# A change to a kernel

A Trainium2 kernel in raw Bass. Each change is traced through the code before it is run; then its result is given, and at the end why.

## The inputs

From the reference program:

~~~python
kernel_name = 'mk_flamingo_gated_d2_seqx_r4_91c05a'
~~~

The reference program's inputs, by name, type and shape:

~~~text
x: float32 [16, 256, 256]
ctx_1024: float32 [16, 256, 256]
g_xattn: float32 [2]
g_ffn: float32 [2]
L0_xattn_W_q: float32 [256, 1024]
L0_xattn_W_k: float32 [256, 64]
L0_xattn_W_v: float32 [256, 64]
L0_xattn_W_o: float32 [1024, 256]
L0_ffn_U1: float32 [256, 64]
L0_ffn_V1: float32 [64, 1024]
L0_ffn_b1: float32 [1024]
L0_ffn_U2: float32 [1024, 64]
L0_ffn_V2: float32 [64, 256]
L0_ffn_b2: float32 [256]
L1_xattn_Wq: float32 [256, 256]
L1_xattn_bq: float32 [256]
L1_xattn_Wk: float32 [256, 256]
L1_xattn_bk: float32 [256]
L1_xattn_Wv: float32 [256, 256]
L1_xattn_bv: float32 [256]
L1_ffn_w_gate: float32 [1024, 256]
L1_ffn_w_up: float32 [1024, 256]
L1_ffn_w_down: float32 [256, 1024]
~~~

## The kernel

This version passes the check below. Parts that the changes do not touch are left out, as marked.

~~~python
from contextlib import ExitStack
import concourse.bass as bass
from concourse import mybir
F32 = mybir.dt.float32
F32R = mybir.dt.float32r
BF16 = mybir.dt.bfloat16
ALU = mybir.AluOpType
ACT = mybir.ActivationFunctionType
AXX = mybir.AxisListType.X
P = 128
LN_EPS = 1e-5
CLIP = 1e-5
MASKED = -1e30
ROUND = 1.5 * 2.0**23
CREDIT = 64
def nth(n):
    return n + CREDIT
def flamingo(nc, x, ctx, g_xattn, g_ffn, Wq0, Wk0, Wv0, Wo0, U1, V1, b1, U2, V2, b2,
             Wq1, bq1, Wk1, bk1, Wv1, bv1, Wg, Wu, Wd, out):
    NB, SEQ, D = x.shape
    DK = Wk0.shape[1]
    PAIRS = Wq0.shape[1] // (2 * DK)
    FF = V1.shape[1]
    TB = SEQ // P
    KD = D // P
    KF = FF // P
    NT = NB * TB
    assert (SEQ, D, DK, PAIRS) == (256, 256, 64, 8) and NB % 2 == 0
    with ExitStack() as whole:
        def sb(name, shape, dt=F32, scope=whole):
            return scope.enter_context(nc.sbuf_tensor(name, shape, dt))
        def sem(name):
            return whole.enter_context(nc.semaphore(name))
        bank = [whole.enter_context(nc.psum_tensor(f"bank{i}", [P, 512], F32)) for i in range(8)]
        x_all = sb("x_all", [P, NT, D])
        ident = sb("ident", [P, P])
# ... lines 37 to 40 left out
        pool_goes, dve_goes, sp_goes = sem("pool_goes"), sem("dve_goes"), sem("sp_goes")
        def counted(name):
            s = sem(name)
            credits.append(s)
            return s
        R = U1.shape[1]
        w_high, w_low = sem("w_high"), sem("w_low")
        wo_low = sem("wo_low")
# ... lines 49 to 78 left out
        def tiles(c, j=0, n=CT):
            return x_all[:, bass.ds(c * CT + j, n), :]
        def chunk_stats(dve, c):
            dve.wait_ge(n_xn, nth(c))
            for t in range(CT):
                dve.bn_stats(fst6[:, t, :], x_all[:, c * CT + t, :])
            dve.drain()
            for t in range(CT):
                i = dve.bn_aggr(fmv[:, t, :], fst6[:, t, :])
            i.then_inc(n_stats, 1)
        def chunk_root(pool, c):
            pool.wait_ge(n_stats, nth(c + 1))
            pool.sem_inc(pool_goes, 1)
            pool.tensor_scalar(fve[:, :], fmv[:, :, 1], LN_EPS, 1.0, ALU.add, ALU.mult).then_inc(n_eps, 1)
            pool.wait_ge(n_eps, nth(c + 1))
            pool.tensor_tensor(frs[:, :], fve[:, :], half[:, 0:CT], ALU.pow).then_inc(n_rstd, 1)
        def chunk_normalise(dve, c):
            dve.wait_ge(n_rstd, nth(c + 1))
            dve.wait_ge(f_xT, nth(c))
            for t in range(CT):
                i = dve.tensor_scalar(fxn[:, t, :], x_all[:, c * CT + t, :], fmv[:, t, 0:1], frs[:, t:t + 1],
                                      ALU.subtract, ALU.mult)
            i.then_inc(n_xn, 1)
# ... lines 102 to 116 left out
        def batch_normalise(pool, b):
            x_b = x_all[:, bass.ds(b * TB, TB), :]
            pool.wait_ge(m_stats, nth(b + 1))
            pool.sem_inc(pool_goes, 1)
            pool.tensor_scalar(mve[:, :], mmv[:, :, 1], LN_EPS, 1.0, ALU.add, ALU.mult).then_inc(m_eps, 1)
            pool.wait_ge(m_eps, nth(b + 1))
            pool.tensor_tensor(mrs[:, :], mve[:, :], half[:, 0:TB], ALU.pow).then_inc(m_rstd, 1)
            pool.tensor_tensor(mxc[:, :, :], x_b, mmv[:, :, 0:1].to_broadcast([P, TB, D]), ALU.subtract).then_inc(m_xc, 1)
# ... lines 125 to 127 left out
            pool.sem_inc(pool_goes, 1)
            pool.tensor_tensor(mxn[:, :, :], mxc[:, :, :], mrs[:, :].unsqueeze(2).to_broadcast([P, TB, D]),
                               ALU.mult).then_inc(m_xn, 1)
            pool.tensor_tensor(x_b, x_b, gbv[:, :].unsqueeze(1).to_broadcast([P, TB, D]),
                               ALU.add).then_inc(m_bias, 1)
        p1 = ExitStack()
        WqH, WqL = (sb(n, [P, KD, 2 * DK * PAIRS], F32R, p1) for n in ("WqH", "WqL"))
        WoH, WoL = (sb(n, [P, PAIRS, D], F32R, p1) for n in ("WoH", "WoL"))
        WkvH, WkvL = (sb(n, [P, KD, 2 * DK], F32R, p1) for n in ("WkvH", "WkvL"))
        mask = sb("mask", [P, 2 * P], F32, p1)
# ... lines 138 to 149 left out
        WKV, WQ, WO, SECOND, THIRD = 0, 1, 2, 3, 6
        def high_part(act, i):
            src, high, low, landed, n = splits[i]
            act.wait_ge(landed, n)
            act.activation(high, src, ACT.Copy).then_inc(w_high, 1)
        def low_part(eng, i):
            src, high, low, landed, n = splits[i]
            eng.wait_ge(w_high, i + 1)
            eng.tensor_tensor(low, src, high.bitcast(F32), ALU.subtract).then_inc(wo_low if i == WO else w_low, 1)
        x_in = [sem("x_in0"), sem("x_in1")]
        ctx_in = [sem("ctx_in0"), sem("ctx_in1")]
        stats_done, var_eps, rstd_done, xc_done, xn_done = (counted(n) for n in (
            "stats_done", "var_eps", "rstd_done", "xc_done", "xn_done"))
        xT_mm, xT_high, xT_low = counted("xT_mm"), counted("xT_high"), counted("xT_low")
        cT_mm, cT_high, cT_low = counted("cT_mm"), counted("cT_high"), counted("cT_low")
        kv_mm, kv_done, v_mm, v_done = (counted(n) for n in ("kv_mm", "kv_done", "v_mm", "v_done"))
# ... lines 166 to 171 stand in the diff
        first_credits = list(credits)
        credits.clear()
        n_stats, n_eps, n_rstd, n_xn, n_bias = (counted(n) for n in ("n_stats", "n_eps", "n_rstd", "n_xn", "n_bias"))
        f_xT, f_xTH, f_xTL = counted("f_xT"), counted("f_xTH"), counted("f_xTL")
        f_p, f_pH, f_pL = counted("f_p"), counted("f_pH"), counted("f_pL")
        f_h, f_gelu, f_q, f_qH, f_qL = (counted(n) for n in ("f_h", "f_gelu", "f_q", "f_qH", "f_qL"))
        f_v, f_res = counted("f_v"), counted("f_res")
        m_stats, m_eps, m_rstd, m_xc, m_xn, m_bias = (counted(n) for n in (
            "m_stats", "m_eps", "m_rstd", "m_xc", "m_xn", "m_bias"))
        a_xT, a_xTH, a_xTL, a_cT, a_cTH, a_cTL = (counted(n) for n in ("a_xT", "a_xTH", "a_xTL", "a_cT", "a_cTH", "a_cTL"))
        a_k, a_kH, a_kL, a_q, a_qH, a_qL, a_v, a_vb = (counted(n) for n in ("a_k", "a_kH", "a_kL", "a_q", "a_qH", "a_qL", "a_v", "a_vb"))
        a_s, a_max, a_bias, a_exp, a_inv, a_pT, a_pTs, a_o, a_res = (counted(n) for n in (
# ... lines 184 to 187 left out
        z_stats, z_eps, z_rstd, z_xn, z_max, z_dq, z_qa, z_qb = (counted(n) for n in (
            "z_stats", "z_eps", "z_rstd", "z_xn", "z_max", "z_dq", "z_qa", "z_qb"))
        z_dq0, z_deq, z_h2, z_nm, z_rd = (counted(n) for n in ("z_dq0", "z_deq", "z_h2", "z_nm", "z_rd"))
        z_zd = counted("z_zd")
        z_xT, z_xTs, z_g, z_u, z_silu, z_h, z_hmax, z_hdq = (counted(n) for n in (
            "z_xT", "z_xTs", "z_g", "z_u", "z_silu", "z_h", "z_hmax", "z_hdq"))
        z_ha, z_hb, z_hT, z_hTs, z_d, z_res = (counted(n) for n in ("z_ha", "z_hb", "z_hT", "z_hTs", "z_d", "z_res"))
# ... lines 195 to 197 left out
        ctx_sb = sb("ctx_sb", [P, 2, TB, D], F32, p1)
        xc, xn = sb("xc", [P, TB, D], F32, p1), sb("xn", [P, TB, D], F32, p1)
# ... lines 200 to 203 left out
        xTH, xTL = (sb(n, [P, 2, KD, SEQ], F32R, p1) for n in ("xTH", "xTL"))
        cTH, cTL = (sb(n, [P, KD, SEQ], F32R, p1) for n in ("cTH", "cTL"))
        k_sb = sb("k_sb", [P, 2, SEQ], F32, p1)
        vT_sb = sb("vT_sb", [P, SEQ], F32, p1)
        v_sb = sb("v_sb", [P, 2, TB * DK], F32, p1)
        q_sb = sb("q_sb", [P, 2, SEQ], F32, p1)
        negmax = sb("negmax", [P, 8, TB], F32, p1)
        rowsum = sb("rowsum", [P, 8, TB], F32, p1)
        rowinv = sb("rowinv", [P, 8, TB], F32, p1)
        BLK = 3 * P
# ... lines 214 to 237 stand in the diff
                def load(b, par):
                    if not isinstance(b, int) or b >= 2:
                        sp.wait_ge(stats_done, nth(b - 1))
                        sp.wait_ge(cT_mm, nth(b - 1))
                    sp.dma_start(x_all[:, bass.ds(b * TB, TB), :],
                                 x[bass.ds(b, 1), :, :].rearrange("a (t p) d -> p (a t) d", p=P)).then_inc(x_in[par], 16)
                    sp.dma_start(ctx_sb[:, par, :, :],
                                 ctx[bass.ds(b, 1), :, :].rearrange("a (t p) d -> p (a t) d", p=P)).then_inc(ctx_in[par], 16)
                for n, w in ((0, Wk0), (1, Wv0)):
                    sp.dma_start(WkvR[:, :, n * DK:(n + 1) * DK], wq_view(w)).then_inc(w_in[0], 16)
# ... lines 248 to 267 left out
                sp.wait_ge(wo_low, 1)
                for i, w in enumerate((Wg, Wu, Wd)):
# ... lines 270 to 273 left out
            def _(pool):
                def root(b):
                    pool.wait_ge(stats_done, nth(b + 1))
                    pool.sem_inc(pool_goes, 1)
                    pool.tensor_scalar(vare[:, :], meanvar[:, :, 1], LN_EPS, 1.0, ALU.add, ALU.mult).then_inc(var_eps, 1)
                    pool.wait_ge(var_eps, nth(b + 1))
                    pool.tensor_tensor(rstd[:, :], vare[:, :], half[:, 0:TB], ALU.pow).then_inc(rstd_done, 1)
                def layernorm(b):
                    pool.wait_ge(rstd_done, nth(b + 1))
                    pool.wait_ge(xT_mm, nth(b))
                    pool.sem_inc(pool_goes, 1)
                    pool.tensor_tensor(xc[:, :, :], x_all[:, bass.ds(b * TB, TB), :],
                                       meanvar[:, :, 0:1].to_broadcast([P, TB, D]), ALU.subtract).then_inc(xc_done, 1)
# ... lines 287 to 308 stand in the diff
                pool.wait_ge(const_done, 3)
                pool.affine_select(out=ident[:, :], in_=ident[:, :], compare_op=ALU.not_equal, fill=1.0,
                                   base=0, pattern=[[-1, P]], channel_multiplier=1).then_inc(const_done, 1)
                pool.affine_select(out=mask[:, P:2 * P], in_=mask[:, P:2 * P], compare_op=ALU.is_ge, fill=MASKED,
                                   base=0, pattern=[[-1, P]], channel_multiplier=1).then_inc(const_done, 1)
                pool.wait_ge(const_done, CONSTS)
                for s in first_credits:
                    pool.sem_inc(s, CREDIT)
                root(0)
                layernorm(0)
                pool.tensor_copy(ident16[:, :], ident[:, :]).then_inc(const_bf16, 1)
                low_part(pool, WO)
                loop(pool, step)
                for s in later_credits:
                    pool.sem_inc(s, CREDIT)
# ... lines 324 to 326 left out
                pool.tensor_scalar(gb2[:, :], gb2[:, :], gates[:, 2:3], 1.0, ALU.mult, ALU.mult)
                pool.wait_ge(w3_in[3], 48)
                pool.tensor_scalar(gbv[:, :], gbv[:, :], gates[:, 1:2], 1.0, ALU.mult, ALU.mult).then_inc(biases_scaled, 1)
            @block.scalar
            def _(act):
                def xT(b, par):
                    act.wait_ge(xT_mm, nth(b + 1))
                    act.activation(xTH[:, par, :, :], prep_bank[:, :].rearrange("p (k n) -> p k n", k=KD), ACT.Copy).then_inc(xT_high, 1)
                def cT(b):
                    act.wait_ge(cT_mm, nth(b + 1))
                    act.activation(cTH[:, :, :], prep_bank[:, :].rearrange("p (k n) -> p k n", k=KD), ACT.Copy).then_inc(cT_high, 1)
                def kv(b, par):
                    act.wait_ge(kv_mm, nth(b + 1))
                    for h in range(2):
                        act.activation(k_sb[h * DK:(h + 1) * DK, par, :], prep_bank[0:DK, 0:SEQ], ACT.Copy)
                    act.wait_ge(v_mm, nth(b))
                    act.activation(vT_sb[DK:P, :], prep_bank[DK:P, 0:SEQ], ACT.Copy).then_inc(kv_done, 1)
                def v(b, par):
# ... lines 345 to 389 stand in the diff
                act.dma_start(gates[:, 2:4], g_ffn.partition_broadcast(P)).then_inc(gates_in, 16)
                high_part(act, WKV)
                cT(0)
                xT(0, 0)
                high_part(act, WQ)
                act.wait_ge(gates_in, 32)
                act.activation(gates[:, :], gates[:, :], ACT.Tanh).then_inc(gates_done, 1)
                kv(0, 0)
                v(0, 0)
                loop(act, step)
                magnitudes(act, 0, WqH[:, :, :].rearrange("p a b -> p (a b)"))
            @block.vector
            def _(dve):
                def stats(b, par):
                    dve.wait_ge(x_in[par], 16 * (b // 2 + 1) if isinstance(b, int) else (b - par) * 8 + 16)
# ... lines 405 to 411 left out
                def low(sem_high, n, dst, src, high, sem_low):
                    dve.wait_ge(sem_high, nth(n))
                    dve.tensor_tensor(dst, src, high.bitcast(F32), ALU.subtract).then_inc(sem_low, 1)
                def xT(b, par):
                    low(xT_high, b + 1, xTL[:, par, :, :], prep_bank[:, :].rearrange("p (k n) -> p k n", k=KD),
                        xTH[:, par, :, :], xT_low)
# ... lines 418 to 444 stand in the diff
                                             op0=ALU.mult, op1=ALU.add).then_inc(x_done, 1)
# ... lines 446 to 477 stand in the diff
                xT(0, 0)
                low_part(dve, WQ)
                dve.wait_ge(gates_done, 1)
                dve.wait_ge(const_done, CONSTS)
                loop(dve, step)
            @block.tensor
            def _(pe):
                def turn(src, k):
                    for t in range(TB):
                        i = pe.transpose(prep_bank[:, k * SEQ + t * P:k * SEQ + (t + 1) * P], src[:, t, k * P:(k + 1) * P], ident[:, :])
                    return i
                def xT(b):
                    pe.wait_ge(xn_done, nth(b + 1))
                    pe.wait_ge(cT_low, nth(b + 1))
                    for k in range(KD):
                        i = turn(xn, k)
                    i.then_inc(xT_mm, 1)
                def cT(b, par):
                    pe.wait_ge(ctx_in[par], 16 * (b // 2 + 1) if isinstance(b, int) else (b - par) * 8 + 16)
                    pe.wait_ge(v_done, nth(b))
                    for k in range(KD):
                        i = turn(ctx_sb[:, par, :, :], k)
                    i.then_inc(cT_mm, 1)
                def kv(b):
                    pe.wait_ge(cT_low, nth(b + 1))
                    pe.wait_ge(xT_low, nth(b + 1))
                    n = 0
                    for k in range(KD):
                        for w, c in ((WkvH, cTH), (WkvL, cTH), (WkvH, cTL)):
                            i = pe.matmul(prep_bank[:, 0:SEQ], w[:, k, :], c[:, k, :], start=(n == 0), stop=(n == 3 * KD - 1))
                            n += 1
                    i.then_inc(kv_mm, 1)
                def v(b):
                    pe.wait_ge(kv_done, nth(b + 1))
                    for t in range(TB):
                        i = pe.matmul(prep_bank[:, SEQ + t * DK:SEQ + (t + 1) * DK], vT_sb[DK:P, t * P:(t + 1) * P],
# ... lines 514 to 602 stand in the diff
                pe.wait_ge(w_low, WKV + 1)
                kv(0)
                v(0)
                pe.wait_ge(w_low, WQ + 1)
                loop(pe, step)
        p1.close()
        ternary = [sb(n, [P, KF * D], BF16) for n in ("wgQ", "wuQ", "wdQ")]
# ... lines 610 to 618 left out
        x_bank, p_bank, h_bank, qq_bank, y_bank = bank[0:2], bank[2], bank[3:5], bank[5], bank[6:8]
# ... lines 620 to 631 left out
        with nc.Block() as block:
            @block.sync
            def _(sp):
# ... lines 635 to 637 left out
            def _(pool):
                def step(c0, k):
                    if inside(c0, k + 2, NC) and not done_before(c0, k + 2):
                        chunk_root(pool, c0 + k + 2)
                    if inside(c0, k + 1, NC):
                        c = c0 + k + 1
                        pool.wait_ge(n_xn, nth(c + 1))
                        pool.tensor_tensor(tiles(c), tiles(c), gb2[:, :].unsqueeze(1).to_broadcast([P, CT, D]),
                                           ALU.add).then_inc(n_bias, 1)
                    if isinstance(c0, int) and c0 > 0 and k <= 3:
                        i = k - 1
                        pool.wait_ge(t_mean, 3)
                        pool.tensor_scalar(raw[:, i, :], raw[:, i, :], wscale[:, i:i + 1], ROUND, ALU.mult, ALU.add).then_inc(t_quant, 1)
                        pool.wait_ge(t_quant, 2 * i + 1)
                        pool.tensor_scalar(ternary[i][:, :], raw[:, i, :], -ROUND, 1.0, ALU.add, ALU.mult).then_inc(t_quant, 1)
# ... lines 653 to 656 left out
            def _(dve):
                def step(c0, k):
# ... lines 659 to 664 left out
                    if inside(c0, k - 1, NC):
                        c = c0 + k - 1
                        dve.wait_ge(n_bias, nth(c + 1))
                        for j in range(2):
                            dve.wait_ge(f_v, nth(2 * c + j + 1))
                            dve.scalar_tensor_tensor(out=tiles(c, 2 * j, 2).rearrange("p t d -> p (t d)"), in0=y_bank[j][:, :],
                                                     scalar=gates[:, 2:3], in1=tiles(c, 2 * j, 2).rearrange("p t d -> p (t d)"),
                                                     op0=ALU.mult, op1=ALU.add).then_inc(f_res, 1)
# ... lines 673 to 682 left out
                    if isinstance(c0, int) and c0 + k == 0:
                        dve.wait_ge(t_total, 1)
                        dve.tensor_scalar(wmean[:, :], y_bank[1][:, 0:3], 1.0 / (D * FF), CLIP, ALU.mult, ALU.max).then_inc(t_mean, 1)
                        dve.wait_ge(t_mean, 1)
                        dve.reciprocal(wscale[:, :], wmean[:, :]).then_inc(t_mean, 1)
                        dve.tensor_scalar(dmean[:, :], wmean[:, 2:3], gates[:, 3:4], None, ALU.mult).then_inc(t_mean, 1)
# ... lines 689 to 692 left out
            def _(act):
# ... lines 694 to 696 left out
                def step(c0, k):
                    if inside(c0, k - 1, NC):
                        act.wait_ge(f_q, nth(c0 + k))
                        act.activation(fqH[:, :], qq_bank[:, :], ACT.Copy).then_inc(f_qH, 1)
                    for f in range(KF):
                        if inside(c0, k, NC):
                            gelu(c0 + k, f)
                        if f == 3 and inside(c0, k + 1, NC):
                            for j in range(KD):
                                act.wait_ge(f_xT, nth(c0 + k + 2))
                                act.activation(fxH[:, j, :], x_bank[j][:, :], ACT.Copy).then_inc(f_xTH, 1)
                    if inside(c0, k + 1, NC):
                        act.wait_ge(f_p, nth(c0 + k + 2))
                        act.activation(fps[:, (k + 1) % 2, :], p_bank[:, :], ACT.Copy).then_inc(f_pH, 1)
# ... lines 711 to 715 left out
            def _(pe):
# ... lines 717 to 732 left out
                def up1(c, par, f):
# ... lines 734 to 736 left out
                    cols = slice(f * P, (f + 1) * P)
                    pe.matmul(h_bank[f % 2][:, :], V1H[:, cols], fps[:, par, :], start=True, stop=False)
                    pe.matmul(h_bank[f % 2][:, :], V1L[:, cols], fps[:, par, :], start=False, stop=True).then_inc(f_h, 1)
                def down2(c, f):
# ... lines 741 to 743 left out
                    for g in (f, f + 1):
                        rows = slice((g % 2) * R, (g % 2) * R + R)
# ... lines 746 to 748 left out
                def up2(c):
                    pe.wait_ge(f_qL, nth(c + 1))
                    for j in range(2):
                        pe.wait_ge(f_res, nth(2 * (c - 1) + j + 1))
                        for t in range(2):
                            cols = slice((2 * j + t) * P, (2 * j + t + 1) * P)
# ... lines 755 to 782 left out
        SCALE = float(D) ** -0.5
# ... lines 784 to 803 left out
        with nc.Block() as block:
            @block.sync
            def _(sp):
# ... lines 807 to 812 left out
            def _(pool):
# ... lines 814 to 821 left out
            def _(act):
                def step(b0, k):
                    b, par = b0 + k, k % 2
                    if inside(b0, k + 2, NB):
                        act.wait_ge(a_xT, nth(b + 3))
                        act.activation(axH[:, par, :, :], halves(xT_b), ACT.Copy).then_inc(a_xTH, 1)
                        act.wait_ge(a_cT, nth(b + 3))
                        act.activation(acH[:, par, :, :], halves(cT_b), ACT.Copy).then_inc(a_cTH, 1)
                    if inside(b0, k + 1, NB):
                        act.wait_ge(a_k, nth(b + 2))
                        for m in range(KD):
                            act.activation(akH[:, m, :], k_b[:, m * SEQ:(m + 1) * SEQ], ACT.Identity, bias=bkT[:, m:m + 1]).then_inc(a_kH, 1)
                    if inside(b0, k, NB):
                        act.wait_ge(a_pT, nth(b + 1))
                        act.activation(apT[:, :, :], halves(pT_b), ACT.Copy).then_inc(a_pTs, 1)
                    if inside(b0, k + 1, NB):
                        act.wait_ge(a_q, nth(b + 2))
                        for m in range(KD):
                            act.activation(aqH[:, m, :], q_b[:, m * SEQ:(m + 1) * SEQ], ACT.Identity, bias=bqT[:, m:m + 1]).then_inc(a_qH, 1)
                        act.wait_ge(a_v, nth(b + 2))
                        act.wait_ge(a_o, nth(TB * (b + 1)))
                        act.activation(av[:, :, :], halves(v_b), ACT.Copy).then_inc(a_vb, 1)
                        act.wait_ge(a_bias, nth(b + 2))
                        for t in range(TB):
                            act.activation(ap_[:, t, :], s_b[:, t * SEQ:(t + 1) * SEQ], ACT.Exp, bias=abias[:, t:t + 1],
                                           scale=SCALE, accum_out=asum[:, t:t + 1]).then_inc(a_exp, 1)
# ... lines 848 to 851 left out
            def _(dve):
                def low(dst, src, high, done):
                    dve.tensor_tensor(dst, src, high.bitcast(F32), ALU.subtract).then_inc(done, 1)
                def low_biased(n, sem_high, dst, src, bias, high, done):
                    for m in range(KD):
                        dve.wait_ge(sem_high, nth(n + KD))
                        dve.scalar_tensor_tensor(out=dst[:, m, :], in0=src[:, m * SEQ:(m + 1) * SEQ], scalar=bias[:, m:m + 1],
                                                 in1=high[:, m, :].bitcast(F32), op0=ALU.add, op1=ALU.subtract).then_inc(done, 1)
                def step(b0, k):
# ... lines 861 to 874 left out
                    if inside(b0, k, NB):
                        dve.wait_ge(m_bias, nth(b + 1))
                        dve.wait_ge(a_o, nth(TB * (b + 1)))
                        for t in range(TB):
                            dve.scalar_tensor_tensor(out=x_all[:, b * TB + t, :], in0=o_b[:, t * D:(t + 1) * D], scalar=ainv[:, t:t + 1],
                                                     in1=x_all[:, b * TB + t, :], op0=ALU.mult, op1=ALU.add).then_inc(a_res, 1)
                    if inside(b0, k + 1, NB):
# ... lines 882 to 884 left out
                        dve.tensor_scalar(abias[:, :], aneg[:, :], SCALE, None, ALU.mult).then_inc(a_bias, 1)
# ... lines 886 to 889 left out
                        dve.tensor_scalar(ainv[:, :], ainv[:, :], gates[:, 1:2], None, ALU.mult).then_inc(a_inv, 1)
# ... lines 891 to 893 left out
            def _(pe):
# ... lines 895 to 899 left out
                def rows(dst, w, aH, aL, done):
# ... lines 901 to 917 left out
                def step(b0, k):
                    b, par = b0 + k, k % 2
                    nxt = 1 - par
                    if inside(b0, k + 2, NB):
# ... lines 922 to 924 left out
                        pe.wait_ge(c_in[par], 16 * ((b + 2) // 2 + 1) if isinstance(b, int) else (b0 + 2 + k - par) * 8 + 16)
# ... lines 926 to 994 left out
        with nc.Block() as block:
            @block.gpsimd
            def _(pool):
                def step(i0, k):
                    i = i0 + k
                    if inside(i0, k + 4, NT):
                        n, par = i + 5, k % 2
                        pool.wait_ge(z_stats, nth(n))
                        pool.sem_inc(pool_goes, 1)
                        pool.tensor_scalar(zve[:, :], zmv[:, 1:2], LN_EPS, 1.0, ALU.add, ALU.mult).then_inc(z_eps, 1)
# ... lines 1005 to 1007 left out
                        pool.sem_inc(pool_goes, 1)
                        pool.tensor_scalar(znm[:, par:par + 1], zmv[:, 0:1], zrs[:, par:par + 1], -1.0, ALU.mult, ALU.mult).then_inc(z_nm, 1)
                    if inside(i0, k, NT):
                        pool.wait_ge(z_ha, nth(i + 1))
                        pool.wait_ge(z_hT, nth(i - 1))
                        pool.sem_inc(pool_goes, 1)
                        pool.tensor_scalar(zhq[:, k % 2, :], zh[:, k % 2, :], -ROUND, 1.0, ALU.add, ALU.mult).then_inc(z_hb, 1)
                        pool.wait_ge(z_res, nth(i - 3))
                        pool.sem_inc(pool_goes, 1)
                        pool.tensor_scalar(zrd[:, k % 4:k % 4 + 1], zhdq[:, :], dmean[:, 0:1], 1.0, ALU.mult, ALU.mult).then_inc(z_rd, 1)
                    if inside(i0, k - 2, NT):
                        pool.wait_ge(z_zd, nth(i - 1))
                        pool.sem_inc(pool_goes, 1)
                        pool.tensor_tensor(x_all[:, i - 2, :], x_all[:, i - 2, :], zd[:, k % 2, :], ALU.add).then_inc(z_res, 1)
                    if inside(i0, k + 3, NT):
                        n, par = i + 4, (k + 3) % 2
                        pool.wait_ge(z_dq, nth(n))
                        pool.sem_inc(pool_goes, 1)
# ... lines 1026 to 1036 left out
            def _(act):
# ... lines 1038 to 1040 left out
                def step(i0, k):
# ... lines 1042 to 1056 left out
                    if inside(i0, k - 2, NT):
# ... lines 1058 to 1060 left out
                        act.activation(zd[:, k % 2, :], d_bank[k % 2][:, 0:D], ACT.Identity,
                                       scale=zrd[:, (k - 2) % 4:(k - 2) % 4 + 1]).then_inc(z_zd, 1)
# ... lines 1063 to 1076 left out
            def _(dve):
# ... lines 1078 to 1125 left out
            def _(pe):
# ... lines 1127 to 1161 left out
                for i in range(3):
                    for half_ in range(2):
                        for n in range(KF):
                            at = half_ * KF + n
                            rows, cols = (at % KF, at // KF) if i < 2 else (at % KD, at // KD)
# ... lines 1167 to 1172 left out
            def _(sp):
# ... lines 1174 to 1207 left out
~~~

## The check

Each version is built for the chip and then run in the instruction-level simulator with its race detector on. The run must end, and the outputs must be finite and agree with the reference within bounds. A version can fail by a data race, a semaphore race, a deadlock, NaN or inf, wrong values, a read of memory that it has not written, or a refusal by the build. The simulator fills memory that was never written with NaN and refuses most reads of bytes that still belong to an earlier tile.

## Change 1, to the kernel above

~~~diff
--- before.py
+++ after.py
@@ -166,6 +166,7 @@
         q_mm, q_done = counted("q_mm"), counted("q_done")
         s_mm, max_done, exp_done, inv_done, norm_done = (counted(n) for n in (
             "s_mm", "max_done", "exp_done", "inv_done", "norm_done"))
+        s_odd = counted("s_odd")
         pT_mm, pT_even, pT_odd = counted("pT_mm"), counted("pT_even"), counted("pT_odd")
         pv_mm, o_high, o_low = counted("pv_mm"), counted("o_high"), counted("o_low")
         wo_mm, x_done = counted("wo_mm"), counted("x_done")
@@ -214,24 +215,30 @@
         probs = sb("probs", [P, 8, BLK], F32, p1)
         probsT = sb("probsT", [P, 2, 2, BLK], F32, p1)
         oH, oL = (sb(n, [P, 2, SEQ], F32R, p1) for n in ("oH", "oL"))
-        q_bank, s_bank, pT_bank, o_bank, wo_bank, prep_bank = (
-            bank[0], bank[1:3], bank[3:5], bank[5], bank[6], bank[7])
-        NPAIR = NB * PAIRS
+        prep_bank, s_bank, pT_bank, o_bank, wo_bank = bank[0], bank[1:4], bank[4:6], bank[6], bank[7]
+        QB = PAIRS // 2
+        NQ = NB * QB
+        s_at = {(0, 0): (s_bank[0][:, 0:P], s_bank[0][:, P:BLK]),
+                (0, 1): (s_bank[1][:, 0:P], s_bank[2][:, 0:SEQ]),
+                (1, 0): (s_bank[0][:, BLK:512], s_bank[2][:, SEQ:512]),
+                (1, 1): (s_bank[1][:, BLK:512], s_bank[1][:, P:BLK])}
         def there(b0, p):
-            return not isinstance(b0, int) or 0 <= b0 * PAIRS + p < NPAIR
+            return not isinstance(b0, int) or 0 <= b0 * QB + p < NQ
         def loop(eng, step):
-            for r in range(-5, 1):
+            for r in range(-2, 1):
                 step(0, r)
             with eng.Fori(0, NB // 2 - 1) as it:
-                for r in range(1, 2 * PAIRS + 1):
+                for r in range(1, 2 * QB + 1):
                     step(it * 2, r)
-            for r in range(1, 2 * PAIRS + 1):
+            for r in range(1, 2 * QB + 1):
                 step(NB - 2, r)
         def batch_of(b0, p):
-            return b0 + p // PAIRS, (p // PAIRS) % 2, p % PAIRS
+            return b0 + p // QB, (p // QB) % 2, p % QB
         def ahead(b0, r, n):
             b, par, _ = batch_of(b0, r)
             return b + n, (par + n) % 2, not isinstance(b, int) or 0 < b + n < NB
+        def slot(p, pr, h):
+            return (p % 2) * 4 + 2 * pr + h
         with nc.Block() as block:
             @block.sync
             def _(sp):
@@ -287,22 +294,24 @@
                     pool.wait_ge(xc_done, nth(b + 1))
                     pool.tensor_tensor(xn[:, :, :], xc[:, :, :], rstd[:, :].unsqueeze(2).to_broadcast([P, TB, D]),
                                        ALU.mult).then_inc(xn_done, 1)
-                def normalise(b0, p, h):
-                    r = (2 * p + h) % 8
-                    pool.wait_ge(inv_done, nth(b0 * PAIRS + p + 1))
+                def normalise(b0, p, pr):
+                    pool.wait_ge(inv_done, nth((b0 * QB + p) * 2 + pr + 1))
                     pool.sem_inc(pool_goes, 1)
-                    pool.tensor_scalar(probs[:, r, 0:P], probs[:, r, 0:P], rowinv[:, r, 0:1], 1.0, ALU.mult, ALU.mult)
-                    pool.tensor_scalar(probs[:, r, P:BLK], probs[:, r, P:BLK], rowinv[:, r, 1:2], 1.0,
-                                       ALU.mult, ALU.mult).then_inc(norm_done, 1)
+                    for h in range(2):
+                        r = slot(p, pr, h)
+                        pool.tensor_scalar(probs[:, r, 0:P], probs[:, r, 0:P], rowinv[:, r, 0:1], 1.0, ALU.mult, ALU.mult)
+                        pool.tensor_scalar(probs[:, r, P:BLK], probs[:, r, P:BLK], rowinv[:, r, 1:2], 1.0,
+                                           ALU.mult, ALU.mult).then_inc(norm_done, 1)
                 def step(b0, r):
-                    if there(b0, r + 3):
-                        normalise(b0, r + 3, 0)
-                        normalise(b0, r + 3, 1)
+                    if there(b0, r):
+                        normalise(b0, r, 1)
                     nb, _, ok = ahead(b0, r, 2)
-                    if r % PAIRS == 5 and ok:
+                    if r % QB == 2 and ok:
                         root(nb)
-                    if r % PAIRS == 6 and ok:
+                    if r % QB == 3 and ok:
                         layernorm(nb)
+                    if there(b0, r + 1):
+                        normalise(b0, r + 1, 0)
                 pool.memset(ident[:, :], 0.0).then_inc(const_done, 1)
                 pool.memset(mask[:, :], 0.0).then_inc(const_done, 1)
                 pool.memset(half[:, :], -0.5).then_inc(const_done, 1)
@@ -345,45 +354,53 @@
                     act.wait_ge(v_mm, nth(b + 1))
                     act.activation(v_sb[:, par, :], prep_bank[:, SEQ:SEQ + TB * DK], ACT.Copy).then_inc(v_done, 1)
                 def q(b0, p):
-                    act.wait_ge(q_mm, nth(b0 * PAIRS + p + 1))
-                    act.wait_ge(s_mm, nth(b0 * PAIRS + p - 1))
-                    act.activation(q_sb[:, p % 2, :], q_bank[:, 0:SEQ], ACT.Copy, scale=DK ** -0.5).then_inc(q_done, 1)
-                def exp(b0, p, h):
-                    g = (b0 * PAIRS + p) * 2 + h
-                    r = (2 * p + h) % 8
+                    u = b0 * QB + p
+                    act.wait_ge(q_mm, nth(u + 1))
+                    act.wait_ge(s_mm, nth(u))
+                    act.activation(q_sb[:, :, :], prep_bank[:, :].rearrange("p (a n) -> p a n", a=2), ACT.Copy,
+                                   scale=DK ** -0.5).then_inc(q_done, 1)
+                def exp(b0, p, pr, h):
+                    g = (b0 * QB + p) * 4 + 2 * pr + h
+                    r = slot(p, pr, h)
                     act.wait_ge(max_done, nth(g + 1))
                     act.activation(probs[:, r, 0:P], probs[:, r, 0:P], ACT.Exp, bias=negmax[:, r, 0:1], scale=-1.0,
                                    accum_out=rowsum[:, r, 0:1])
                     act.activation(probs[:, r, P:BLK], probs[:, r, P:BLK], ACT.Exp, bias=negmax[:, r, 1:2], scale=-1.0,
                                    accum_out=rowsum[:, r, 1:2]).then_inc(exp_done, 1)
-                def pT(b0, p):
-                    act.wait_ge(pT_mm, nth((b0 * PAIRS + p) * 2 + 2))
-                    act.activation(probsT[:, p % 2, 1, :], pT_bank[1][:, 0:BLK], ACT.Copy).then_inc(pT_odd, 1)
+                def pT(b0, p, pr):
+                    act.wait_ge(pT_mm, nth((b0 * QB + p) * 4 + 2 * pr + 2))
+                    act.activation(probsT[:, pr, 1, :], pT_bank[1][:, 0:BLK], ACT.Copy).then_inc(pT_odd, 1)
                 def o(b0, p):
-                    act.wait_ge(pv_mm, nth(b0 * PAIRS + p + 1))
-                    act.activation(oH[:, p % 2, :], o_bank[:, 0:SEQ], ACT.Copy).then_inc(o_high, 1)
+                    act.wait_ge(pv_mm, nth(b0 * QB + p + 1))
+                    act.activation(oH[:, :, :], o_bank[:, :].rearrange("p (a n) -> p a n", a=2), ACT.Copy).then_inc(o_high, 1)
                 def step(b0, r):
                     nb, npar, ok = ahead(b0, r, 1)
+                    if there(b0, r - 1):
+                        o(b0, r - 1)
+                    if ok and r % QB == 0:
+                        cT(nb)
+                    if ok and r % QB == 1:
+                        xT(nb, npar)
+                    if ok and r % QB == 2:
+                        kv(nb, npar)
+                    if ok and r % QB == 3:
+                        v(nb, npar)
                     if there(b0, r):
-                        o(b0, r)
-                    if ok and r % PAIRS == 1:
-                        cT(nb)
-                    if ok and r % PAIRS == 2:
-                        xT(nb, npar)
-                    if ok and r % PAIRS == 3:
-                        kv(nb, npar)
-                    if ok and r % PAIRS == 4:
-                        v(nb, npar)
-                    if there(b0, r + 3):
-                        exp(b0, r + 3, 0)
-                        exp(b0, r + 3, 1)
-                    if there(b0, r + 5):
-                        q(b0, r + 5)
+                        pT(b0, r, 0)
+                    if there(b0, r + 1):
+                        exp(b0, r + 1, 0, 0)
+                        exp(b0, r + 1, 0, 1)
+                    if there(b0, r):
+                        pT(b0, r, 1)
+                    if there(b0, r + 1):
+                        exp(b0, r + 1, 1, 0)
                     if there(b0, r + 2):
-                        pT(b0, r + 2)
-                    if isinstance(b0, int) and b0 * PAIRS + r == -5:
+                        q(b0, r + 2)
+                    if there(b0, r + 1):
+                        exp(b0, r + 1, 1, 1)
+                    if isinstance(b0, int) and b0 * QB + r == -2:
                         high_part(act, WO)
-                    if isinstance(b0, int) and b0 * PAIRS + r == NPAIR - 4:
+                    if isinstance(b0, int) and b0 * QB + r == NQ - 2:
                         for i in range(SECOND, THIRD):
                             high_part(act, i)
                 act.dma_start(gates[:, 0:2], g_xattn.partition_broadcast(P)).then_inc(gates_in, 16)
@@ -418,27 +435,29 @@
                 def cT(b):
                     low(cT_high, b + 1, cTL[:, :, :], prep_bank[:, :].rearrange("p (k n) -> p k n", k=KD),
                         cTH[:, :, :], cT_low)
-                def rowmax(b0, p, h):
-                    r = (2 * p + h) % 8
-                    u = b0 * PAIRS + p
+                def rowmax(b0, p, pr):
+                    u = b0 * QB + p
                     dve.wait_ge(s_mm, nth(u + 1))
-                    dve.wait_ge(pT_mm, nth((u - 4) * 2 + h + 1))
-                    dve.sem_inc(dve_goes, 1)
-                    dve.tensor_tensor_reduce(probs[:, r, 0:P], s_bank[h][:, 0:P], mask[:, P:2 * P], -1.0, -MASKED * 10,
-                                             ALU.add, ALU.min, negmax[:, r, 0:1])
-                    dve.tensor_tensor_reduce(probs[:, r, P:BLK], s_bank[h][:, P:BLK], mask[:, :], -1.0, -MASKED * 10,
-                                             ALU.add, ALU.min, negmax[:, r, 1:2]).then_inc(max_done, 1)
-                def inverse(b0, p):
-                    r = (2 * p) % 8
-                    dve.wait_ge(exp_done, nth((b0 * PAIRS + p) * 2 + 2))
+                    for h in range(2):
+                        r = slot(p, pr, h)
+                        first, second = s_at[(pr, h)]
+                        dve.wait_ge(pT_mm, nth((u - 2) * 4 + 2 * pr + h + 1))
+                        dve.sem_inc(dve_goes, 1)
+                        dve.tensor_tensor_reduce(probs[:, r, 0:P], first, mask[:, P:2 * P], -1.0, -MASKED * 10,
+                                                 ALU.add, ALU.min, negmax[:, r, 0:1])
+                        dve.tensor_tensor_reduce(probs[:, r, P:BLK], second, mask[:, :], -1.0, -MASKED * 10,
+                                                 ALU.add, ALU.min, negmax[:, r, 1:2]).then_inc(max_done, 1)
+                def inverse(b0, p, pr):
+                    r = slot(p, pr, 0)
+                    dve.wait_ge(exp_done, nth((b0 * QB + p) * 4 + 2 * pr + 2))
                     dve.reciprocal(rowinv[:, r:r + 2, :], rowsum[:, r:r + 2, :]).then_inc(inv_done, 1)
-                def pT(b0, p):
-                    dve.wait_ge(pT_mm, nth((b0 * PAIRS + p) * 2 + 1))
-                    dve.tensor_copy(probsT[:, p % 2, 0, :], pT_bank[0][:, 0:BLK]).then_inc(pT_even, 1)
+                def pT(b0, p, pr):
+                    dve.wait_ge(pT_mm, nth((b0 * QB + p) * 4 + 2 * pr + 1))
+                    dve.tensor_copy(probsT[:, pr, 0, :], pT_bank[0][:, 0:BLK]).then_inc(pT_even, 1)
                 def o(b0, p):
-                    low(o_high, b0 * PAIRS + p + 1, oL[:, p % 2, :], o_bank[:, 0:SEQ], oH[:, p % 2, :], o_low)
+                    low(o_high, b0 * QB + p + 1, oL[:, :, :], o_bank[:, :].rearrange("p (a n) -> p a n", a=2), oH[:, :, :], o_low)
                 def residual(b):
-                    dve.wait_ge(wo_mm, nth((b + 1) * PAIRS))
+                    dve.wait_ge(wo_mm, nth((b + 1) * QB))
                     dve.scalar_tensor_tensor(out=x_all[:, bass.ds(b * TB, TB), :].rearrange("p t d -> p (t d)"),
                                              in0=wo_bank[:, :], scalar=gates[:, 0:1],
                                              in1=x_all[:, bass.ds(b * TB, TB), :].rearrange("p t d -> p (t d)"),
@@ -446,32 +465,35 @@
                 def step(b0, r):
                     nb, npar, ok = ahead(b0, r, 1)
                     second, spar, some = ahead(b0, r, 2)
-                    b = b0 + r // PAIRS
+                    b = b0 + r // QB
                     if there(b0, r):
-                        o(b0, r)
-                    if ok and r % PAIRS == 1:
+                        inverse(b0, r, 1)
+                    if there(b0, r - 1):
+                        o(b0, r - 1)
+                    if there(b0, r + 1):
+                        rowmax(b0, r + 1, 0)
+                    if there(b0, r):
+                        pT(b0, r, 0)
+                    if ok and r % QB == 0:
                         cT(nb)
-                    if ok and r % PAIRS == 2:
+                    if ok and r % QB == 1:
                         xT(nb, npar)
-                    if r % PAIRS == 0 and (not isinstance(b, int) or b >= 1):
+                    if there(b0, r + 1):
+                        rowmax(b0, r + 1, 1)
+                    if there(b0, r):
+                        pT(b0, r, 1)
+                    if there(b0, r + 1):
+                        inverse(b0, r + 1, 0)
+                    if isinstance(b, int) and b0 * QB + r == NQ - 1:
+                        chunk_stats(dve, 0)
+                        for i in range(SECOND, SECOND + 3):
+                            low_part(dve, i)
+                    if isinstance(b, int) and b0 * QB + r == NQ:
+                        chunk_normalise(dve, 0)
+                    if r % QB == 0 and (not isinstance(b, int) or b >= 1):
                         residual(b - 1)
-                    if there(b0, r + 2):
-                        pT(b0, r + 2)
-                    if there(b0, r + 3):
-                        inverse(b0, r + 3)
-                    if isinstance(b, int) and b0 * PAIRS + r == NPAIR - 3:
-                        chunk_stats(dve, 0)
-                        low_part(dve, SECOND)
-                    if isinstance(b, int) and b0 * PAIRS + r == NPAIR - 2:
-                        low_part(dve, SECOND + 1)
-                    if isinstance(b, int) and b0 * PAIRS + r == NPAIR - 1:
-                        low_part(dve, SECOND + 2)
-                        chunk_normalise(dve, 0)
-                    if some and r % PAIRS == 4:
+                    if some and r % QB == 2:
                         stats(second, spar)
-                    if there(b0, r + 4):
-                        rowmax(b0, r + 4, 0)
-                        rowmax(b0, r + 4, 1)
                 stats(0, 0)
                 low_part(dve, WKV)
                 cT(0)
@@ -514,89 +536,105 @@
                                       ident[DK:P, DK:P], start=True, stop=True)
                     i.then_inc(v_mm, 1)
                 def q(b0, p):
-                    u = b0 * PAIRS + p
+                    u = b0 * QB + p
                     b, par, j = batch_of(b0, p)
                     if j == 0:
                         pe.wait_ge(xT_low, nth(b + 1))
                     pe.wait_ge(q_done, nth(u))
-                    cols = slice(j * P, (j + 1) * P)
-                    n = 0
-                    for k in range(KD):
-                        for w, c in ((WqH, xTH), (WqL, xTH), (WqH, xTL)):
-                            i = pe.matmul(q_bank[:, 0:SEQ], w[:, k, cols], c[:, par, k, :], start=(n == 0), stop=(n == 3 * KD - 1))
-                            n += 1
+                    if isinstance(b0, int) and u == 0:
+                        pe.wait_ge(v_done, nth(1))
+                    nb, _, ok = ahead(b0, p - 2, 1)
+                    if ok:
+                        pe.wait_ge((cT_low, xT_low, kv_done, v_done)[(p - 2) % QB], nth(nb + 1))
+                    for pr in range(2):
+                        cols = slice((2 * j + pr) * P, (2 * j + pr + 1) * P)
+                        n = 0
+                        for k in range(KD):
+                            for w, c in ((WqH, xTH), (WqL, xTH), (WqH, xTL)):
+                                i = pe.matmul(prep_bank[:, pr * SEQ:(pr + 1) * SEQ], w[:, k, cols], c[:, par, k, :],
+                                              start=(n == 0), stop=(n == 3 * KD - 1))
+                                n += 1
                     i.then_inc(q_mm, 1)
                 def scores(b0, p):
-                    u = b0 * PAIRS + p
+                    u = b0 * QB + p
                     b, par, j = batch_of(b0, p)
                     if j == 0:
                         pe.wait_ge(kv_done, nth(b + 1))
                     pe.wait_ge(q_done, nth(u + 1))
-                    pe.wait_ge(max_done, nth(2 * u))
-                    for t in range(TB):
-                        for h in range(2):
+                    pe.wait_ge(max_done, nth(4 * u))
+                    for even, odd in (((0, 0), (0, 1)), ((0, 1), (0, 0)), ((1, 0), (1, 1)), ((1, 1), (1, 0))):
+                        for h, (pr, t) in enumerate((even, odd)):
                             rows = slice(h * DK, h * DK + DK)
-                            i = pe.matmul(s_bank[h][:, t * P:t * P + (t + 1) * P], q_sb[rows, p % 2, t * P:(t + 1) * P],
+                            if (pr, t, h) == (1, 1, 0):
+                                pe.wait_ge(s_odd, nth(u + 1))
+                            i = pe.matmul(s_at[(pr, h)][t], q_sb[rows, pr, t * P:(t + 1) * P],
                                           k_sb[rows, par, 0:(t + 1) * P], start=True, stop=True)
+                            if (pr, t, h) == (0, 1, 1):
+                                i.then_inc(s_odd, 1)
                     i.then_inc(s_mm, 1)
-                def pT(b0, p, h):
-                    u = b0 * PAIRS + p
-                    pe.wait_ge(norm_done, nth(2 * u + h + 1))
-                    pe.wait_ge((pT_even, pT_odd)[h], nth(u))
-                    r = (2 * p + h) % 8
-                    for n, c in enumerate((0, P, 2 * P)):
-                        i = pe.transpose(pT_bank[h][:, n * P:(n + 1) * P], probs[:, r, c:c + P], ident[:, :])
-                    i.then_inc(pT_mm, 1)
+                def pT(b0, p, pr):
+                    u = b0 * QB + p
+                    for h in range(2):
+                        pe.wait_ge(norm_done, nth(4 * u + 2 * pr + h + 1))
+                        pe.wait_ge((pT_even, pT_odd)[h], nth(2 * u + pr))
+                        r = slot(p, pr, h)
+                        for n, c in enumerate((0, P, 2 * P)):
+                            i = pe.transpose(pT_bank[h][:, n * P:(n + 1) * P], probs[:, r, c:c + P], ident[:, :])
+                        i.then_inc(pT_mm, 1)
                 def values(b0, p):
-                    u = b0 * PAIRS + p
+                    u = b0 * QB + p
                     b, par, j = batch_of(b0, p)
-                    pe.wait_ge(pT_even, nth(u + 1))
-                    pe.wait_ge(pT_odd, nth(u + 1))
+                    pe.wait_ge(pT_even, nth(2 * u + 2))
+                    pe.wait_ge(pT_odd, nth(2 * u + 2))
                     pe.wait_ge(o_low, nth(u))
                     if j == 0:
                         pe.wait_ge(v_done, nth(b + 1))
-                    for t in range(TB):
-                        for h in range(2):
-                            i = pe.matmul(o_bank[h * DK:(h + 1) * DK, t * P:SEQ], v_sb[:, par, t * DK:(t + 1) * DK],
-                                          probsT[:, p % 2, h, t * SEQ:t * SEQ + SEQ - t * P], start=(t == 0), stop=(t == 1))
+                    for pr in range(2):
+                        for t in range(TB):
+                            for h in range(2):
+                                i = pe.matmul(o_bank[h * DK:(h + 1) * DK, pr * SEQ + t * P:(pr + 1) * SEQ], v_sb[:, par, t * DK:(t + 1) * DK],
+                                              probsT[:, pr, h, t * SEQ:t * SEQ + SEQ - t * P], start=(t == 0), stop=(t == 1))
                     i.then_inc(pv_mm, 1)
                 def project(b0, p):
-                    u = b0 * PAIRS + p
+                    u = b0 * QB + p
                     b, par, j = batch_of(b0, p)
                     pe.wait_ge(o_low, nth(u + 1))
                     if j == 0:
                         pe.wait_ge(x_done, nth(b))
                     n = 0
-                    for t in range(TB):
-                        for o, w in ((oH, WoH), (oH, WoL), (oL, WoH)):
-                            i = pe.matmul(wo_bank[:, t * D:(t + 1) * D], o[:, p % 2, t * P:(t + 1) * P], w[:, j, :],
-                                          start=(j == 0 and n == 0), stop=(j == PAIRS - 1), skip_group_check=True)
-                            n += 1
+                    for pr in range(2):
+                        for t in range(TB):
+                            for o, w in ((oH, WoH), (oH, WoL), (oL, WoH)):
+                                i = pe.matmul(wo_bank[:, t * D:(t + 1) * D], o[:, pr, t * P:(t + 1) * P], w[:, 2 * j + pr, :],
+                                              start=(j == 0 and n == 0), stop=(j == QB - 1), skip_group_check=True)
+                                n += 1
                     i.then_inc(wo_mm, 1)
                 def step(b0, r):
                     nb, npar, ok = ahead(b0, r, 1)
+                    if there(b0, r + 1):
+                        scores(b0, r + 1)
+                    if ok:
+                        pe.wait_ge(q_done, nth(b0 * QB + r + 2))
+                    if ok and r % QB == 0:
+                        cT(nb, npar)
+                    if ok and r % QB == 1:
+                        xT(nb)
+                    if ok and r % QB == 2:
+                        kv(nb)
+                    if ok and r % QB == 3:
+                        v(nb)
+                    if there(b0, r):
+                        pT(b0, r, 0)
+                    if there(b0, r - 1):
+                        if isinstance(b0, int) and b0 * QB + r - 1 == 0:
+                            pe.wait_ge(wo_low, 1)
+                        project(b0, r - 1)
+                    if there(b0, r):
+                        pT(b0, r, 1)
                     if there(b0, r + 2):
-                        pT(b0, r + 2, 0)
-                    if there(b0, r + 5):
-                        q(b0, r + 5)
-                    if there(b0, r + 2):
-                        pT(b0, r + 2, 1)
-                    if there(b0, r + 4):
-                        scores(b0, r + 4)
-                    if there(b0, r + 1):
-                        values(b0, r + 1)
+                        q(b0, r + 2)
                     if there(b0, r):
-                        if isinstance(b0, int) and b0 * PAIRS + r == 0:
-                            pe.wait_ge(wo_low, 1)
-                        project(b0, r)
-                    if ok and r % PAIRS == 0:
-                        cT(nb, npar)
-                    if ok and r % PAIRS == 1:
-                        xT(nb)
-                    if ok and r % PAIRS == 2:
-                        kv(nb)
-                    if ok and r % PAIRS == 3:
-                        v(nb)
+                        values(b0, r)
                 pe.wait_ge(const_done, CONSTS)
                 cT(0, 0)
                 xT(0)
~~~

### Trace

1. The hunks, in order.
 - A new counted semaphore `s_odd`, placed before `first_credits = list(credits)`.
 - Banks: prep is bank 0, scores banks 1-3, pT banks 4-5, o bank 6, wo bank 7. `q_bank` goes. `QB` = 4 double pairs a batch; the map `s_at`; a loop from -2 to 0, then 1..8; `slot`.
 - Pool: `normalise(b0, p, pr)` does two heads; step order and LN places change.
 - ScalarE: `q` copies [P, 512] from `prep_bank`; `exp`, `pT` per pr; new step order.
 - VectorE: `rowmax`, `inverse`, `pT`, `o`, `residual` regrouped; new step order.
 - TensorE: `q` into `prep_bank`, `scores` through `s_at` with `s_odd`, `pT`, `values`, `project`; new step order.

2. Shapes of `s_at`. P=128, BLK=384, SEQ=256. (0,0): bank1 0:128 and 128:384. (0,1): bank2 0:128 and bank3 0:256. (1,0): bank1 384:512 and bank3 256:512. (1,1): bank2 384:512 and bank2 128:384. All are disjoint, widths 128 and 256, matching `(t+1)*P`. Bank 3 is full, bank 1 full, bank 2 full.

3. Does a score matmul of head 0 (rows 0:64) and one of head 1 (rows 64:128), different row tiles, meet in one bank at once? The Trainium skill's PSUM page says row tiles writing one bank concurrently collide. The key of `s_at` is `(pr, h)` and its index is t. Order: the tuple `((0,0),(0,1))` gives h=0 (pr0,t0): bank1; h=1 (pr0,t1): `s_at[(0,1)][1]` bank3. Next h=0 (0,1): bank1 128:384; h=1 (0,0): bank2. Next h=0 (1,0): bank1 384; h=1 (1,1): `s_at[(1,1)][1]` bank2. Last h=0 (1,1): `s_at[(1,0)][1]` bank3; h=1 (1,0): bank2 384. Head 0 uses bank1 ×3, then bank3; head 1 uses bank3, then bank2 ×3. Only bank 3 is shared: written by head 1 first, by head 0 seventh, and the seventh waits `s_odd` >= nth(u+1), incremented by `(0,1,1)`, the first bank-3 write. That orders the pair. Across units, `max_done` >= nth(4u) implies the reads, which followed `s_mm` of the last matmul in program order. Both clear.

4. `s_odd` credit: the name is bound before `first_credits`, so Pool adds 64; nth(1)=65 after one increment.

5. TensorE then ScalarE and VectorE order over `prep_bank`. Prologue: PE runs cT(0), xT(0), kv(0), v(0), loop. Step(0,-2): `there(0,-1)` false; `ahead(0,-2,1)`: p//4=-1, b=-1, nb=0, `0 < 0` false; q(0,0) runs with u=0: waits xT_low, q_done nth(0), v_done nth(1). v_done follows ScalarE's read of v; kv_done earlier. `ahead(0, -2, 1)` again false. ScalarE step -2: q(0,0) waits q_mm nth(1), s_mm nth(0). Good. VectorE's reads of prep for xT(0) and cT(0) finished by xT_low.

6. Step(0,-1): PE scores none (r+1=0 → scores(0,0) yes, `there(0,0)`). It waits q_done nth(1). q(0,1): u=1, q_done nth(1); ok false. ScalarE: exp(0,0,0), exp(0,0,1), exp(0,1,0), q(0,1) waits q_mm nth(2) and s_mm nth(1), exp(0,1,1). VectorE: rowmax(0,0), rowmax(0,1), inverse(0,0). Pool: normalise(0,0,0). `exp(1,0)` needs rowmax(0,1), which precedes inverse(0,0) on VectorE; rowmax needs only s_mm and pT_mm nth((0-2)*4+...), at most 64. No cycle.

7. Step(0,0): PE: scores(1) waits q_done nth(2), max_done nth(4). ok: nb=1, wait `q_done` nth(2); cT(1) into prep. It waits ctx_in[1] and v_done nth(1). pT(0,0) waits norm_done 1,2. q(0,2) later waits cT_low nth(2). ScalarE: cT(1), pT(0,0), exp(1,0,*), pT(0,1), exp(1,1,0), q(2), exp(1,1,1). VectorE: inverse(0,1), rowmax(1,0), pT(0,0), cT(1), rowmax(1,1), pT(0,1), inverse(1,0). Pool: normalise(0,1), then normalise(1,0).
 Chain: PE pT(0,1) waits norm of (0,1), from inverse(0,1), first on VectorE, needing exp(0,1,1), at the end of ScalarE's previous step after q(1); q(1) precedes on PE. Then ScalarE pT(0,1) waits PE pT(0,1), before it PE pT(0,0), whose evacuations are earlier on both queues. VectorE pT(0,0) before cT(1): PE issued cT(1), then pT(0,0); fine. ScalarE cT first, fine. exp(1,0,*) needs rowmax(1,0), needing scores(1), first on PE. q(2) needs PE q(2), after pT(0,1) and cT_low (VectorE cT(1) done before rowmax(1,1)). exp(1,1,0) needs rowmax(1,1), before it VectorE pT(0,0), all earlier. No cycle.

8. `values(0)` at the end of step 0 waits pT_even/odd nth(2): evacuations of both pr. Does `probsT[:, pr]` get overwritten before values reads it? The unit 1 copy into probsT[:,0] waits `pT_mm` of PE's pT(1,0), in step 1, after values(0) in PE order; matmuls complete in program order per the Trainium skill's TensorE page. Ordered.

9. o: step 1 ScalarE o(0) waits pv_mm nth(1); VectorE o(0) waits o_high. oH write versus project(u-1) reads: o(1) waits pv_mm of values(1), issued in step 1 after project(0). Ordered. values(1) waits o_low nth(1): VectorE finished o_bank read, and o_high precedes.

10. `values` start flags: partitions h*64, columns per pr. For pr=1, t=0 `start=True` clears has_written bits of bank 6 for those quadrants, but pr=0's group is complete by then (t=1 issued). Within pr, heads use different quadrants. t=0 writes columns 0:256 with start, t=1 writes 128:256 accumulating. Fine. In q, group pr=0 ends before pr=1 starts, also fine. Contraction there is full 128 rows, one row tile.

11. wo: `project` j==0 and n==0 only, start once; n continues over pr, so t=1's first matmul finds bits cleared and overwrites. Weight `w[:, 2*j+pr, :]` covers 0..7. `residual` waits nth((b+1)*4), matching one increment a unit. VectorE residual(b-1) at r%4==0: step r=4 for b=1 waits wo_mm 4, project(3) at PE step 4, which needs o_low nth(4) from VectorE o(3) earlier in step 4. PE project(3) follows pT(4,0), needing norm (4,0), inverse(4,0) done step 3. Fine. In the prologue r=0: b=0 skipped.

12. `slot` reuse: unit u rows (p%2)*4; exp of u-2 etc. rowmax waits pT_mm nth((u-2)*4+2pr+h+1), the transpose that last read that row. rowinv/rowsum: inverse(u) overwrites rowinv read by normalise(u-2), already ordered by norm→pT_mm. negmax row read by exp(u-2), same chain. Good.

13. Prep sharing at middle trips, r=1: PE waits q_done nth(b0*4+3), then xT(1) over prep, after cT_low nth(2). ScalarE q(2) at step 0 done. q(3) waits `(…)[(3-2)%4]`= xT_low nth(2). r=2: kv waits both lows, q_done nth(4); q(4) waits kv_done; j==0 waits xT_low nth(2). r=3: v writes prep columns 256:384 after q_done nth(5); q(5) waits v_done. kv's `vT_sb` rewrite: ScalarE waits v_mm nth(b). At r=2, `k_sb[:, par]` is of batch b-2, whose last scores finished. kv on ScalarE reads prep 0:256, later v 256:384. xT's xTH[:, par] of batch nb overwrites batch nb-2's, whose q all ran. Last batch: ok false for integer b=NB-1, and q waits nothing extra; prep then holds only q, guarded by q_done. r=8 of the middle loop: ahead parity 0, nb=b0+3; consistent, register-valued.

14. Register-loop `ok` at `ahead(b0, p-2, 1)` in q: with r=p-2 same as step; consistent. For the integer tail p runs up to 7 via r=5; `there` bounds it. o of the last unit, r-1=7 at r=8: o(7), project(7), residual at r=8 b=NB. chunk_normalise precedes residual at r=8: `b0*QB+r == NQ` with b0=NB-2, r=8, true. It needs n_rstd from chunk_root, left out on Pool and later; the credits for n_stats are given after the Pool loop. `chunk_stats` runs at r=7 (NQ-1) on x_all tiles 0..CT-1. These must hold residuals: CT is 4, two batches; chunk 0 covers batches 0,1, finished for NB≥4; if NB=2, residual(1) comes after.

15. Does VectorE at step NQ wait on Pool in a cycle? chunk_normalise waits n_rstd, produced by chunk_root(0), whose call stands after Pool's loop in the omitted lines. Pool's loop ends with normalise(NQ-1,1), at step r=7, needing inverse at VectorE step 7, before chunk_stats. At r=8 Pool has no work. Earlier code put chunk_normalise at NPAIR-1; here the last inverse comes before chunk_stats and chunk_normalise, so VectorE's order is consistent. `n_rstd` threshold 65 needs the credit, given by Pool after its loop; fine. low_part(SECOND..+2) waits w_high from ScalarE at r = NQ-2 → step 6, end. Fine. Those destinations lie in unseen buffers: if `splits` places them over p1 memory the lines are left out.

16. LN on Pool: root at r%4==2 for batch b+2, layernorm at 3. stats VectorE at r%4==2 end: `ahead(…,2)`. r=-2: b=-1, nb=1, ok true when NB>1: stats(1) at r=-2, root(1) at -2, layernorm(1) at -1. layernorm(1) waits xT_mm nth(1): PE prologue xT(0). xT(1) on PE at r=1 waits xn_done nth(2). At r=2: stats(2), x_in from load(2), which waits stats_done nth(1), cT_mm nth(1). Pool root before normalise(r+1,0), root waits stats at VectorE step end after inverse(r+1,0); VectorE's step does not need Pool's normalise(r+1,0) within that step: rowmax(r+1) needs pT of u-2, pT(r,1) needs norm(r,1), issued first. No cycle. layernorm(3) waits xT_mm nth(2): xT(1), issued at r=1. Fine. meanvar overwrite by stats(b): at r=2 against layernorm's read: stats guards are left out.

17. Pool WAR: `normalise` reads rowinv row ranges per slot, covered. VectorE operands: `tensor_tensor_reduce` reads one PSUM and one SBUF input; legal. ScalarE and VectorE reading the same bank at once: prep: VectorE low waits high. o bank: same. Score banks: only VectorE reads. pT banks: bank 4 VectorE, bank 5 ScalarE. PE writing pT bank 5 while VectorE reads bank 4: distinct. PE writes bank 0 half v while ScalarE reads? v waits kv_done. q's `s_mm` nth(u) protects q_sb.

18. PE write to wo bank against residual: x_done nth(b) guards. Forecast: every place closed. The riskiest new access is the bank 3 pair of row tiles, closed by `pe.wait_ge(s_odd, nth(u + 1))`; next the shared `prep_bank`, closed by the per-step tuple wait in `q`. A residual doubt lies in the unprinted neighbours, such as the tail sequence. The forecast is a pass.

Verdict before the run: it passes the check (chance of passing: 77 in 100).

### Result

The version passed the check. It also gave the right result on a Trainium2 chip.

## Why change 1 passed

A near version failed with a data race:

~~~text
PsumBankConflict: PSUM bank conflict (core 0): PE WRITE(bank3) and the earlier PE WRITE(bank3) both use PSUM bank 3, partitions 0-31, and nothing orders them: the earlier instruction is PE instruction #30 and engine PE is only synchronized with PE instructions through #28. PSUM collision: two Tensor Engine matmuls from different row tiles (stationary operands at SBUF partitions 64 and 0, tiling mode 64x128) write the same PSUM bank quadrant (partitions 0-127 and 0-127) without ordering. The PE array runs different row tiles of one tiling mode concurrently; on trn2 this is NRT error 1004 (PSUM_COLLISION) at 4 or more fp32 columns per matmul and silently wrong sums at 1-2 columns.
[cut]
~~~

From that version to this one:

~~~diff
--- before.py
+++ after.py
@@ -167,4 +167,5 @@
         s_mm, max_done, exp_done, inv_done, norm_done = (counted(n) for n in (
             "s_mm", "max_done", "exp_done", "inv_done", "norm_done"))
+        s_odd = counted("s_odd")
         pT_mm, pT_even, pT_odd = counted("pT_mm"), counted("pT_even"), counted("pT_odd")
         pv_mm, o_high, o_low = counted("pv_mm"), counted("o_high"), counted("o_low")
@@ -484,13 +485,12 @@
                     if there(b0, r + 1):
                         inverse(b0, r + 1, 0)
+                    if isinstance(b, int) and b0 * QB + r == NQ - 1:
+                        chunk_stats(dve, 0)
+                        for i in range(SECOND, SECOND + 3):
+                            low_part(dve, i)
+                    if isinstance(b, int) and b0 * QB + r == NQ:
+                        chunk_normalise(dve, 0)
                     if r % QB == 0 and (not isinstance(b, int) or b >= 1):
                         residual(b - 1)
-                    if isinstance(b, int) and b0 * QB + r == NQ - 2:
-                        chunk_stats(dve, 0)
-                        low_part(dve, SECOND)
-                    if isinstance(b, int) and b0 * QB + r == NQ - 1:
-                        low_part(dve, SECOND + 1)
-                        low_part(dve, SECOND + 2)
-                        chunk_normalise(dve, 0)
                     if some and r % QB == 2:
                         stats(second, spar)
@@ -566,6 +566,10 @@
                         for h, (pr, t) in enumerate((even, odd)):
                             rows = slice(h * DK, h * DK + DK)
+                            if (pr, t, h) == (1, 1, 0):
+                                pe.wait_ge(s_odd, nth(u + 1))
                             i = pe.matmul(s_at[(pr, h)][t], q_sb[rows, pr, t * P:(t + 1) * P],
                                           k_sb[rows, par, 0:(t + 1) * P], start=True, stop=True)
+                            if (pr, t, h) == (0, 1, 1):
+                                i.then_inc(s_odd, 1)
                     i.then_inc(s_mm, 1)
                 def pT(b0, p, pr):
~~~

The easiest place to break is score bank 3, which head 1 of the first pair and head 0 of the second pair now write. The old code gave each head its own bank, `s_bank[h]`. The new `s_at` sends `(0, 1)` with t=1 to `s_bank[2][:, 0:SEQ]` and `(1, 0)` with t=1 to `s_bank[2][:, SEQ:512]`. The heads' stationary rows start at partitions 0 and 64, so these are different row tiles.

The rule is in the skill's PSUM page and in the message: different row tiles of one tiling mode must not write one bank quadrant without synchronisation. Disjoint columns and queue order are not enough.

The second matmul, `(0, 1, 1)`, increments `s_odd` on completion. The seventh, `(1, 1, 0)`, waits `nth(u + 1)`. The other six stay in bank 1 (head 0) or bank 2 (head 1).

The near version lacked these lines; its only other difference is the tail order. Its message names two PE writes to bank 3 with operands at 64 and 0. The pair is therefore likely matmuls two and seven.

Its tail order likely hid a second fault, not run. `chunk_stats` waits `n_xn` at `nth(0)`, 64, a credit apparently given after Pool's loop. Placed at `NQ - 2`, it blocks the `inverse(NQ-1, 1)` which Pool's last `normalise` needs. At `NQ - 1` it stands after that inverse.

The trace in hindsight. Step 3 decided it: its eight destinations recount correctly, and `s_odd` orders the only shared bank. Step 6 first says "PE scores none"; `there(0, 0)` is true and `scores(0, 0)` runs, as the same sentence then admits. Step 16's "layernorm(3) waits xT_mm nth(2)" has the wrong batch: at r=3 the call is `layernorm(2)`, and batch 3 would wait `nth(3)`. Step 13's "ahead parity 0" is the parity of batch `b0 + 2`; for `nb` = `b0 + 3` the parity that `ahead` returns is 1, and the code uses that. Steps 14 and 15 missed that `chunk_stats` itself waits for the `n_xn` credit; the order they found, inverse before `chunk_stats`, still closes it. Step 15's place for `chunk_root(0)` and step 14's CT of 4 rest on left-out lines, as do step 16's `stats` guards. The pass settles these doubts for the tested inputs only.

To carry over. When score tiles of two heads with stationary operands at different start partitions are repacked into shared PSUM banks, list the bank of every matmul in issue order, and require a completion wait or an explicit drain between different row tiles of one tiling mode that share a bank quadrant.
